# First raw-semaphore version of a fused two-layer pre-norm graph network kernel: three streamed passes over the adjacency, with degree, normalisation and residual stages on five engines

A Trainium2 kernel in raw Bass, reviewed for correctness before it was run.

## The reference

~~~python
import numpy as np
import jax
import jax.numpy as jnp
def _softmax(x, axis=-1):
    return jax.nn.softmax(x, axis=axis)
def _gelu(x):
    return jax.nn.gelu(x, approximate=True)
def _silu(x):
    return jax.nn.silu(x)
def _sigmoid(x):
    return jax.nn.sigmoid(x)
def _layernorm(x, axis=-1, eps=1e-5):
    m = jnp.mean(x, axis=axis, keepdims=True)
    v = jnp.var(x, axis=axis, keepdims=True)
    return (x - m) / jnp.sqrt(v + eps)
def _scatter_add(tgt, idx, src, axis=0):
    return tgt.at[idx].add(src)
def _segment_sum(src, seg, n):
    return jax.ops.segment_sum(src, seg, n)
kernel_name = 'mk_adj_preln_d2_adj_128_b20718'
def setup_inputs(seed: int = 0):
    np.random.seed(seed)
    _w = jnp.asarray
    def _rec_inputs():
        import jax
        import jax.numpy as jnp
        _gk = jax.random.key(seed)
        x = -0.0005207 + 1.001 * jax.random.normal(jax.random.fold_in(_gk, 1), (8192, 128), jnp.float32)
        _a = jax.random.bernoulli(jax.random.fold_in(_gk, 2), 0.000488281, (8192, 8192))
        _a = jnp.logical_or(_a, jnp.swapaxes(_a, -1, -2))
        _a = jnp.logical_or(_a, jnp.eye(8192, dtype=bool))
        _af = _a.astype(jnp.float32)
        adj = _af
        return x, adj
    x, adj = _rec_inputs()
    def _L0_gnn_setup():
        import jax, jax.numpy as jnp
        import numpy as np
        N = 16384
        U = 128
        AVG_DEGREE = 32
        key = jax.random.key(seed)
        kx, ka, kw = jax.random.split(key, 3)
        x = jax.random.normal(kx, (N, U), dtype=jnp.float32)
        adj = (jax.random.uniform(ka, (N, N)) < AVG_DEGREE / N).astype(jnp.float32)
        W = jax.random.normal(kw, (U, U), dtype=jnp.float32) * 0.05
        b = jnp.zeros((U,), dtype=jnp.float32)
        return {'x': x, 'adj': adj, 'W': W, 'b': b}
    _L0_gnn_all = _L0_gnn_setup()
    _L0_gnn_in = {k: v for k, v in _L0_gnn_all.items() if k in ('W', 'b', )}
    del _L0_gnn_all
    def _L1_gnn_setup():
        import jax, jax.numpy as jnp
        import numpy as np
        N = 8192
        D_IN = 128
        D_OUT = 128
        key = jax.random.key(seed)
        k1, k2, k3, k4 = jax.random.split(key, 4)
        x = jax.random.normal(k1, (N, D_IN), dtype=jnp.float32)
        adj = jax.random.uniform(k2, (N, N), dtype=jnp.float32)
        W = jax.random.normal(k3, (D_OUT, D_IN), dtype=jnp.float32) * (1.0 / np.sqrt(D_IN))
        b = jax.random.normal(k4, (D_OUT,), dtype=jnp.float32) * 0.01
        return {'x': x, 'adj': adj, 'W': W, 'b': b}
    _L1_gnn_all = _L1_gnn_setup()
    _L1_gnn_in = {k: v for k, v in _L1_gnn_all.items() if k in ('W', 'b', )}
    del _L1_gnn_all
    return {
        "x": x,
        "adj": adj,
        "L0_gnn_W": _L0_gnn_in["W"],
        "L0_gnn_b": _L0_gnn_in["b"],
        "L1_gnn_W": _L1_gnn_in["W"],
        "L1_gnn_b": _L1_gnn_in["b"],
    }
def reference(x, adj, L0_gnn_W, L0_gnn_b, L1_gnn_W, L1_gnn_b):
    import jax
    import jax.numpy as jnp
    def _L0_gnn_ref(x, adj, W, b):
        import jax, jax.numpy as jnp
        import numpy as np
        N = 16384
        U = 128
        AVG_DEGREE = 32
        adj = jax.lax.stop_gradient(adj)
        neigh1 = adj @ x
        x1 = jax.nn.swish(neigh1 @ W + b)
        neigh2 = adj @ x1
        x2 = jax.nn.swish(neigh2 @ W + b)
        return x2
    def _L1_gnn_ref(x, adj, W, b):
        import jax, jax.numpy as jnp
        import numpy as np
        N = 8192
        D_IN = 128
        D_OUT = 128
        a_hat = adj + jnp.eye(adj.shape[0], dtype=adj.dtype)
        d_inv_sqrt = jnp.sum(a_hat, axis=1) ** (-0.5)
        a_norm = a_hat * d_inv_sqrt[:, None] * d_inv_sqrt[None, :]
        out = a_norm @ x
        out = out @ W.T + b
        return out
    h = jnp.maximum(_layernorm(x, axis=-1), 0.0)
    x = x + _L0_gnn_ref(h, adj, L0_gnn_W, L0_gnn_b)
    h = jnp.maximum(_layernorm(x, axis=-1), 0.0)
    x = x + _L1_gnn_ref(h, adj, L1_gnn_W, L1_gnn_b)
    return x
_drawn_inputs = setup_inputs
def setup_inputs(seed=0):
    import zlib
    import numpy as np
    out = dict(_drawn_inputs(seed))
    spreads = {'L0_gnn_b': (0.0, 0.1)}
    factors = {'L1_gnn_b': 25.821}
    for name, (base, spread) in spreads.items():
        noise = np.random.default_rng([zlib.crc32(name.encode()), seed]).standard_normal(out[name].shape)
        drawn = base * np.exp(spread * noise) if base else spread * noise
        out[name] = jnp.asarray(drawn.astype(out[name].dtype))
    for name, factor in factors.items():
        out[name] = (out[name] * factor).astype(out[name].dtype)
    return out
~~~

## The kernel

A first version; none has passed the check yet.

The kernel streams the transposed adjacency three times through a four-slot ring and accumulates each 512-node chunk of neighbour sums in PSUM over 64 matmuls. Pass 0 also reduces the tiles on VectorE to get degrees. Passes 0 and 1 apply the shared weight and swish, and pass 1 adds the residual and prepares the second normalised features scaled by the inverse square-root degree. Pass 2 adds the self loop through an identity matmul, projects, rescales and adds bias and residual. Each engine runs its own stream with hand-counted semaphores, with the first turn peeled and the rest in a loop.

~~~python
import numpy as np
import concourse.bass as bass
from concourse import mybir
from contextlib import ExitStack
F32 = mybir.dt.float32
I32 = mybir.dt.int32
ALU = mybir.AluOpType
ACT = mybir.ActivationFunctionType
AX = mybir.AxisListType
P = 128
N = 8192
D = 128
NB = N // P
CW = 512
CB = CW // P
NC = N // CW
TB = 4
TC = NB // TB
RING = 4
EPS = 1e-5
RSQRT_STEPS = 14
MAGIC = float(0x5F3759DF)
HUGE = 3e38
def rsqrt(nc, dve, v, r, a, step, call):
    count = [RSQRT_STEPS * call]
    def link(ins):
        ins.then_inc(step, 1)
        count[0] = count[0] + 1
        dve.wait_ge(step, count[0])
    link(nc.vector.tensor_scalar(r.bitcast(I32), v.bitcast(I32), 1, None, ALU.logical_shift_right))
    link(nc.vector.tensor_scalar(r.bitcast(I32), r.bitcast(I32), -1.0, MAGIC, ALU.mult, ALU.add))
    for _ in range(3):
        link(nc.vector.tensor_tensor(a, r, r, ALU.mult))
        link(nc.vector.tensor_tensor(a, a, v, ALU.mult))
        link(nc.vector.tensor_scalar(a, a, -0.5, 1.5, ALU.mult, ALU.add))
        link(nc.vector.tensor_tensor(r, r, a, ALU.mult))
def program(nc, x, adj, w0, b0, w1t, b1, out):
    adj_t = adj.rearrange("(t p) n -> t p n", p=P)
    x_v = x.rearrange("(j p) d -> p j d", p=P)
    out_v = out.rearrange("(j p) d -> p j d", p=P)
    ctx = ExitStack()
    with ctx:
        def sb(name, shape, dt=F32):
            return ctx.enter_context(nc.sbuf_tensor(name, shape, dt))
        def pb(name):
            return ctx.enter_context(nc.psum_tensor(name, [P, CW], F32))
        def sem(name):
            return ctx.enter_context(nc.semaphore(name))
        xn_dram = nc.dram_tensor("xn_scratch", [N, D], F32, kind="Internal").ap()
        xn_v = xn_dram.rearrange("(j p) d -> p j d", p=P)
        node_a = sb("node_a", [P, NB * D])
        node_b = sb("node_b", [P, NB * D])
        ring = sb("ring", [P, RING * TB * CW])
        w_sb = sb("w_sb", [P, 2 * D])
        b_sb = sb("b_sb", [P, 2 * D])
        ident = sb("ident", [P, P])
        ones = sb("ones", [P, P])
        stats = sb("stats", [P, NB * 6])
        mv = sb("mv", [P, NB * 2])
        var = sb("var", [P, NB])
        rstd = sb("rstd", [P, NB])
        tmp = sb("tmp", [P, NB])
        nmr = sb("nmr", [P, NB])
        deg = sb("deg", [P, NB])
        dinv = sb("dinv", [P, NB])
        degacc = sb("degacc", [P, 2 * CW])
        degtile = sb("degtile", [P, CW])
        own = sb("own", [P, 2 * CW])
        nT = sb("nT", [P, 2 * CW])
        zb = sb("zb", [P, CW])
        sig = sb("sig", [P, CW])
        xch = sb("xch", [P, 2 * CW])
        xnew = sb("xnew", [P, 2 * CW])
        neigh_ps = [pb("neigh0_ps"), pb("neigh1_ps")]
        z_ps = pb("z_ps")
        misc_ps = pb("misc_ps")
        x_in, w_in = sem("x_in"), sem("w_in")
        tile_in = [sem(f"tile_in{s}") for s in range(RING)]
        consts_set, ident_zero = sem("consts_set"), sem("ident_zero")
        stat_done, aggr_done, var_done, newton = sem("stat_done"), sem("aggr_done"), sem("var_done"), sem("newton")
        nmr_done = sem("nmr_done")
        h_ready = sem("h_ready")
        tile_mm = sem("tile_mm")
        tile_red = sem("tile_red")
        neigh_done, nT_ready, z_done = sem("neigh_done"), sem("nT_ready"), sem("z_done")
        degacc_done, dcol_done, deg_done, dinv_done = sem("degacc_done"), sem("dcol_done"), sem("deg_done"), sem("dinv_done")
        degstep = sem("degstep")
        zb_ready, sig_ready, node_ready = sem("zb_ready"), sem("sig_ready"), sem("node_ready")
        xch_in = [sem("xch_in0"), sem("xch_in1")]
        own_ready = sem("own_ready")
        xb_ready = sem("xb_ready")
        xn_ready, xn_out = sem("xn_ready"), [sem("xn_out0"), sem("xn_out1")]
        stats_ready = sem("stats_ready")
        out_ready, out_done = sem("out_ready"), [sem("out_done0"), sem("out_done1")]
        sdone = sem("sdone")
        def blocks(buf, first, n):
            return buf[:, bass.ds(first * D, n * D)]
        def b3(ap):
            return ap.rearrange("p (j d) -> p j d", d=D)
        def bias(which):
            return b_sb[:, which * D:(which + 1) * D].unsqueeze(1).to_broadcast([P, CB, D])
        def chunks(eng, body):
            body(0, True)
            with eng.Fori(1, NC // 2) as turn:
                body(turn, False)
        block = ctx.enter_context(nc.Block())
        @block.sync
        def _(sp):
            for q in range(4):
                sp.dma_start(b3(node_b[:, q * 16 * D:(q + 1) * 16 * D]), x_v[:, q * 16:(q + 1) * 16, :]).then_inc(x_in, 16)
                if q == 0:
                    sp.dma_start(w_sb[:, 0:D], w0).then_inc(w_in, 16)
                    sp.dma_start(w_sb[:, D:2 * D], w1t).then_inc(w_in, 16)
                    sp.dma_start(b_sb[:, 0:D], b0.to_broadcast([P, D])).then_inc(w_in, 16)
                    sp.dma_start(b_sb[:, D:2 * D], b1.to_broadcast([P, D])).then_inc(w_in, 16)
            def load_pass(p):
                def body(turn, first):
                    for par in range(2):
                        c = turn * 2 + par
                        t = c + NC * p
                        for i in range(TC):
                            g = t * TC + i
                            if not (p == 0 and first and par == 0 and i < RING):
                                sp.wait_ge(tile_mm, g - RING + 1)
                                if p == 0:
                                    sp.wait_ge(tile_red, g - RING + 1)
                            sp.dma_start(ring[:, (i % RING) * TB * CW:(i % RING + 1) * TB * CW],
                                         adj_t[bass.ds(c * TC + i, 1), :, :].rearrange("o p n -> p (o n)")
                                         ).then_inc(tile_in[i % RING], 16)
                chunks(sp, body)
            for p in range(3):
                load_pass(p)
        @block.gpsimd
        def _(pool):
            nc.gpsimd.memset(ident[:, :], 0.0).then_inc(ident_zero, 1)
            pool.wait_ge(ident_zero, 1)
            nc.gpsimd.affine_select(out=ident[:, :], in_=ident[:, :], compare_op=ALU.not_equal, fill=1.0, base=0,
                                    pattern=[[-1, P]], channel_multiplier=1).then_inc(consts_set, 1)
            for p, src in ((1, x_v), (2, xn_v)):
                def body(turn, first):
                    for par in range(2):
                        c = turn * 2 + par
                        if p == 1 and not first:
                            pool.wait_ge(xn_ready, c - 1)
                        if p == 2:
                            pool.wait_ge(*((xn_ready, NC - 1 + par) if first else (xb_ready, c - 1)))
                        if p == 2:
                            for s in range(2):
                                if first and par == 0:
                                    pool.wait_ge(xn_out[s], 16 * NC // 2)
                        pool.dma_start(b3(xch[:, par * CW:(par + 1) * CW]), src[:, bass.ds(c * CB, CB), :]
                                       ).then_inc(xch_in[par], 16)
                        if p == 2:
                            if first:
                                pool.wait_ge(node_ready, 2 * NC)
                            else:
                                pool.wait_ge(neigh_done, c - 1)
                            nc.gpsimd.tensor_copy(own[:, par * CW:(par + 1) * CW], blocks(node_a, c * CB, CB)).then_inc(own_ready, 1)
                chunks(pool, body)
        @block.tensor
        def _(pe):
            pe.wait_ge(consts_set, 2)
            pe.wait_ge(w_in, 64)
            def project(t, par, p, first=False):
                pe.wait_ge(nT_ready, t + 1)
                if not first:
                    pe.wait_ge(zb_ready, t)
                w = w_sb[:, 0:D] if p < 2 else w_sb[:, D:2 * D]
                for b in range(CB):
                    last = nc.tensor.matmul(z_ps[:, b * D:(b + 1) * D], nT[:, par * CW + b * P:par * CW + (b + 1) * P], w,
                                            start=True, stop=True)
                last.then_inc(z_done, 1)
                if p == 0:
                    pe.wait_ge(degacc_done, t + 1)
                    if not first:
                        pe.wait_ge(deg_done, t)
                    for b in range(CB):
                        last = nc.tensor.matmul(misc_ps[:, b:b + 1], degacc[:, par * CW + b * P:par * CW + (b + 1) * P],
                                                ones[:, 0:1], start=True, stop=True)
                    last.then_inc(dcol_done, 1)
            for p in range(3):
                h = node_b if p == 1 else node_a
                def body(turn, first):
                    for par in range(2):
                        c = turn * 2 + par
                        t = c + NC * p
                        for i in range(TC):
                            pe.wait_ge(tile_in[i % RING], 16 * (t * (TC // RING) + i // RING + 1))
                            if p == 0 and first and par == 0 and i % 4 == 0:
                                pe.wait_ge(h_ready, i // 4 + 1)
                            if p > 0 and first and par == 0:
                                pe.wait_ge(node_ready, NC * (p - 1) + i + 1)
                            for q in range(TB):
                                j = i * TB + q
                                rhs = ring[:, ((i % RING) * TB + q) * CW:((i % RING) * TB + q + 1) * CW]
                                last = nc.tensor.matmul(neigh_ps[par][:, :], h[:, j * D:(j + 1) * D], rhs,
                                                        start=(j == 0), stop=(j == NB - 1 and p < 2))
                            last.then_inc(tile_mm, 1)
                            if i == 1 and not (first and par == 0 and p == 0):
                                project(t - 1, 1 - par, p - 1 if first and par == 0 else p, first and p == 0)
                        if p == 2:
                            pe.wait_ge(own_ready, c + 1)
                            for b in range(CB):
                                o = par * CW + b * D
                                last = nc.tensor.matmul(neigh_ps[par][:, b * P:(b + 1) * P], own[:, o:o + D], ident[:, :],
                                                        start=False, stop=(b == CB - 1))
                            last.then_inc(neigh_done, 1)
                chunks(pe, body)
            project(3 * NC - 1, 1, 2)
        @block.scalar
        def _(act):
            for j in range(NB):
                if j % 16 == 0:
                    act.wait_ge(nmr_done, j // 16 + 1)
                last = nc.scalar.activation(node_a[:, j * D:(j + 1) * D], node_b[:, j * D:(j + 1) * D], ACT.Relu,
                                            bias=nmr[:, j:j + 1], scale=rstd[:, j:j + 1])
                if j % 16 == 15:
                    last.then_inc(h_ready, 1)
            def finish(t, c, par, p):
                act.wait_ge(*((neigh_done, c + 1) if p == 2 else (tile_mm, TC * (t + 1))))
                nc.scalar.copy(nT[:, par * CW:(par + 1) * CW], neigh_ps[par][:, :]).then_inc(nT_ready, 1)
                if p < 2:
                    act.wait_ge(zb_ready, t + 1)
                    nc.scalar.activation(sig[:, :], zb[:, :], ACT.Sigmoid).then_inc(sig_ready, 1)
                if p == 1:
                    act.wait_ge(stats_ready, c + 1)
                    for b in range(CB):
                        last = nc.scalar.activation(blocks(node_a, c * CB + b, 1), xnew[:, par * CW + b * D:par * CW + (b + 1) * D],
                                                    ACT.Relu, bias=nmr[:, b:b + 1], scale=rstd[:, b:b + 1])
                    last.then_inc(node_ready, 1)
                    act.wait_ge(xn_ready, c + 1)
                    act.dma_start(xn_v[:, bass.ds(c * CB, CB), :], b3(xnew[:, par * CW:(par + 1) * CW])).then_inc(xn_out[par], 16)
                if p == 2:
                    act.wait_ge(out_ready, c + 1)
                    act.dma_start(out_v[:, bass.ds(c * CB, CB), :], b3(xnew[:, par * CW:(par + 1) * CW])).then_inc(out_done[par], 16)
            for p in range(3):
                def body(turn, first):
                    for par in range(2):
                        c = turn * 2 + par
                        finish(c + NC * p, c, par, p)
                chunks(act, body)
            for par in range(2):
                act.wait_ge(out_done[par], 16 * NC // 2)
        @block.vector
        def _(dve):
            nc.vector.memset(ones[:, :], 1.0).then_inc(consts_set, 1)
            dve.wait_ge(consts_set, 1)
            call = 0
            for q in range(4):
                dve.wait_ge(x_in, 16 * (q + 1))
                for j in range(q * 16, q * 16 + 16):
                    last = nc.vector.bn_stats(stats[:, j * 6:j * 6 + 6], node_b[:, j * D:(j + 1) * D])
                last.then_inc(stat_done, 1)
                dve.wait_ge(stat_done, q + 1)
                for j in range(q * 16, q * 16 + 16):
                    last = nc.vector.bn_aggr(mv[:, j * 2:j * 2 + 2], stats[:, j * 6:j * 6 + 6])
                last.then_inc(aggr_done, 1)
                dve.wait_ge(aggr_done, q + 1)
                mq = mv[:, q * 32:q * 32 + 32].rearrange("p (j s) -> p j s", s=2)
                s = slice(q * 16, q * 16 + 16)
                nc.vector.tensor_scalar(var[:, s], mq[:, :, 1], EPS, None, ALU.add).then_inc(var_done, 1)
                dve.wait_ge(var_done, q + 1)
                rsqrt(nc, dve, var[:, s], rstd[:, s], tmp[:, s], newton, call)
                call += 1
                nc.vector.scalar_tensor_tensor(nmr[:, s], mq[:, :, 0], -1.0, rstd[:, s], ALU.mult, ALU.mult).then_inc(nmr_done, 1)
            def finish(t, c, par, p, first):
                zb3, z3 = b3(zb[:, :]), b3(z_ps[:, :])
                dve.wait_ge(z_done, t + 1)
                if p == 0:
                    nc.vector.tensor_tensor(zb3, z3, bias(0), ALU.add).then_inc(zb_ready, 1)
                    dve.wait_ge(dcol_done, t + 1)
                    nc.vector.tensor_scalar(deg[:, bass.ds(c * CB, CB)], misc_ps[:, 0:CB], 1.0, None, ALU.add).then_inc(deg_done, 1)
                    dve.wait_ge(sig_ready, t + 1)
                    nc.vector.tensor_tensor(blocks(node_b, c * CB, CB), zb[:, :], sig[:, :], ALU.mult).then_inc(node_ready, 1)
                if p == 1:
                    x_c, xn = xch[:, par * CW:(par + 1) * CW], xnew[:, par * CW:(par + 1) * CW]
                    nc.vector.tensor_tensor(zb3, z3, bias(0), ALU.add).then_inc(zb_ready, 1)
                    dve.wait_ge(sig_ready, t + 1)
                    nc.vector.tensor_tensor(zb[:, :], zb[:, :], sig[:, :], ALU.mult).then_inc(sdone, 1)
                    dve.wait_ge(sdone, t - NC + 1)
                    dve.wait_ge(xch_in[par], 16 * (turn_of(c, par) + 1))
                    if not first:
                        dve.wait_ge(xn_out[par], 16 * turn_of(c, par))
                        dve.wait_ge(node_ready, NC + c - 1)
                    nc.vector.tensor_tensor(xn, x_c, zb[:, :], ALU.add).then_inc(xn_ready, 1)
                    dve.wait_ge(xn_ready, c + 1)
                    for b in range(CB):
                        last = nc.vector.bn_stats(stats[:, b * 6:b * 6 + 6], xn[:, b * D:(b + 1) * D])
                    last.then_inc(stat_done, 1)
                    dve.wait_ge(stat_done, 4 + c + 1)
                    for b in range(CB):
                        last = nc.vector.bn_aggr(mv[:, b * 2:b * 2 + 2], stats[:, b * 6:b * 6 + 6])
                    last.then_inc(aggr_done, 1)
                    dve.wait_ge(aggr_done, 4 + c + 1)
                    mq = mv[:, 0:2 * CB].rearrange("p (j s) -> p j s", s=2)
                    nc.vector.tensor_scalar(var[:, 0:CB], mq[:, :, 1], EPS, None, ALU.add).then_inc(var_done, 1)
                    dve.wait_ge(var_done, 4 + c + 1)
                    if not (first and par == 0):
                        dve.wait_ge(node_ready, NC + c)
                    rsqrt(nc, dve, var[:, 0:CB], rstd[:, 0:CB], tmp[:, 0:CB], newton, c + 5)
                    nc.vector.tensor_tensor(rstd[:, 0:CB], rstd[:, 0:CB], dinv[:, bass.ds(c * CB, CB)], ALU.mult).then_inc(nmr_done, 1)
                    dve.wait_ge(nmr_done, 4 + c + 1)
                    nc.vector.scalar_tensor_tensor(nmr[:, 0:CB], mq[:, :, 0], -1.0, rstd[:, 0:CB], ALU.mult, ALU.mult).then_inc(stats_ready, 1)
                if p == 2:
                    x_c, o = xch[:, par * CW:(par + 1) * CW], xnew[:, par * CW:(par + 1) * CW]
                    dd = dinv[:, bass.ds(c * CB, CB)].unsqueeze(2).to_broadcast([P, CB, D])
                    nc.vector.tensor_tensor(zb3, z3, dd, ALU.mult).then_inc(zb_ready, 1)
                    dve.wait_ge(zb_ready, t + 1)
                    dve.wait_ge(xch_in[par], 16 * (NC // 2 + turn_of(c, par) + 1))
                    if first:
                        dve.wait_ge(xn_out[par], 16 * (NC // 2))
                    else:
                        dve.wait_ge(out_done[par], 16 * turn_of(c, par))
                    nc.vector.tensor_tensor(b3(o), b3(x_c), bias(1), ALU.add).then_inc(xb_ready, 1)
                    dve.wait_ge(xb_ready, c + 1)
                    nc.vector.tensor_tensor(o, o, zb[:, :], ALU.add).then_inc(out_ready, 1)
            def turn_of(c, par):
                return turn_now[0]
            turn_now = [0]
            for p in range(3):
                def body(turn, first):
                    turn_now[0] = turn
                    for par in range(2):
                        c = turn * 2 + par
                        t = c + NC * p
                        if p == 0:
                            acc = degacc[:, par * CW:(par + 1) * CW]
                            for i in range(TC):
                                g = t * TC + i
                                dve.wait_ge(tile_in[i % RING], 16 * (t * (TC // RING) + i // RING + 1))
                                if i == 0 and not first:
                                    dve.wait_ge(dcol_done, t - 1)
                                til = ring[:, (i % RING) * TB * CW:(i % RING + 1) * TB * CW].rearrange("p (q n) -> p n q", q=TB)
                                nc.vector.tensor_reduce(acc if i == 0 else degtile[:, :], til, AX.X, ALU.add).then_inc(tile_red, 1)
                                dve.wait_ge(tile_red, g + 1)
                                if i > 0:
                                    last = nc.vector.tensor_tensor(acc, acc, degtile[:, :], ALU.add)
                                    last.then_inc(degacc_done if i == TC - 1 else degstep, 1)
                                    if i < TC - 1:
                                        dve.wait_ge(degstep, t * (TC - 2) + i)
                        finish(t, c, par, p, first)
                chunks(dve, body)
                if p == 0:
                    dve.wait_ge(deg_done, NC)
                    rsqrt(nc, dve, deg[:, :], dinv[:, :], tmp[:, :], newton, 4)
                    nc.vector.tensor_tensor(dinv[:, :], dinv[:, :], deg[:, :], ALU.mult).then_inc(dinv_done, 1)
                    dve.wait_ge(dinv_done, 1)
                    nc.vector.reciprocal(dinv[:, :], dinv[:, :]).then_inc(dinv_done, 1)
                    nc.vector.tensor_scalar(tmp[:, :], deg[:, :], 0.0, HUGE, ALU.is_lt, ALU.mult).then_inc(dinv_done, 1)
                    dve.wait_ge(dinv_done, 3)
                    nc.vector.tensor_scalar(tmp[:, :], tmp[:, :], HUGE, None, ALU.mult).then_inc(dinv_done, 1)
                    dve.wait_ge(dinv_done, 4)
                    nc.vector.tensor_tensor(tmp[:, :], tmp[:, :], tmp[:, :], ALU.subtract).then_inc(dinv_done, 1)
                    dve.wait_ge(dinv_done, 5)
                    nc.vector.tensor_tensor(dinv[:, :], dinv[:, :], tmp[:, :], ALU.add).then_inc(dinv_done, 1)
                    dve.wait_ge(dinv_done, 6)
def kernel(x, adj, L0_gnn_W, L0_gnn_b, L1_gnn_W, L1_gnn_b):
    import concourse.bacc as bacc
    from concourse.bass_utils import run_bass_kernel_spmd
    nc = bacc.Bacc("TRN2", target_bir_lowering=False, num_devices=1)
    tiles = np.asarray(adj).reshape(NC, CW, TC, TB, P).transpose(0, 2, 4, 3, 1)
    arrays = {
        "x": np.ascontiguousarray(x),
        "adj": np.ascontiguousarray(tiles).reshape(NC * TC * P, TB * CW),
        "w0": np.ascontiguousarray(L0_gnn_W),
        "b0": np.ascontiguousarray(L0_gnn_b).reshape(1, D),
        "w1t": np.ascontiguousarray(np.asarray(L1_gnn_W).T),
        "b1": np.ascontiguousarray(L1_gnn_b).reshape(1, D),
    }
    args = [nc.dram_tensor(k, a.shape, mybir.dt.from_np(a.dtype), kind="ExternalInput").ap() for k, a in arrays.items()]
    out = nc.dram_tensor("out", (N, D), F32, kind="ExternalOutput").ap()
    program(nc, *args, out)
    r = run_bass_kernel_spmd(nc, [arrays], core_ids=[0])
    return r.results[0]["out"]
~~~

## The check

The check is the build for the chip, then a run in the instruction-level simulator with its race detector on. The run must end, and the outputs must be finite and agree with the reference within bounds. The ways it can end:

A. it passes
B. a data race: two accesses to the same memory (SBUF, PSUM or DRAM) that nothing orders, a PSUM bank conflict among them
C. a semaphore race: a wait that different increments can meet, or an increment or clear that is not ordered with a wait and can change what the wait sees
D. deadlock or hang: instructions wait on each other for ever, whether the build finds the cycle, the simulator stops, or the run times out
E. NaN or inf turns up in an output or on the way
F. wrong values: finite, but they differ from the reference by more than the check allows
G. a read of memory that was never written or still holds another tile's data, or an access out of bounds
H. the build refuses the kernel: no space, an operand or instruction that the hardware rules do not allow, or a check of the builder such as low-precision accumulation
I. the chip stops the program with an error

## The review, before the run

**Start-up semaphores (least trust).** `consts_set` has two producers that nothing orders. They are the Pool `affine_select` and the VectorE `memset(ones...)`, each adding 1.
- PE waits for 2, which needs both and is sound.
- VectorE runs `dve.wait_ge(consts_set, 1)`, and either increment alone can meet it. VectorE never reads `ones`, so no data is damaged, but the wait is ambiguous.

`x_in` has the same shape. SP issues four x loads, each `.then_inc(x_in, 16)`, with no wait between them. VectorE then waits `16 * (q + 1)` and reads quarter q of `node_b`.
- The Trainium skill's "DMA: Bandwidth & Descriptors" says that a DMA's 16 increments come from engines that finish independently, and that in-flight transfers sharing a semaphore can fill each other's count.
- The value 16 therefore does not prove that quarter 0 has landed. The value 64 would prove all four.
- `w_in` is waited only at its full 64, and `tile_in`, `xch_in`, `xn_out` and `out_done` are split by slot or parity. `x_in` is the exception.

**Ring reuse across the pass 0 to pass 1 boundary.** In pass 0 a ring slot has two readers, PE and VectorE. SP waits for both, but the second wait is under `if p == 0: sp.wait_ge(tile_red, g - RING + 1)`.
- Tile g=256 is the first of pass 1 and overwrites the slot of tile 252. SP waits only for `tile_mm` >= 253.
- SP's last `tile_red` wait was at g=255, for 252, which covers tiles 0..251.
- PE next joins VectorE's reductions in `project(15)`, through `degacc_done` 16. That comes after tile 257's matmuls.
- Loads 256..259 are therefore unordered against the `tensor_reduce` reads of tiles 252..255. This is a real data race, but it comes about 256 tiles into the run, long after the start-up waits.

**Other buffers, checked safe.**
- `neigh_ps[par]`: `project(t)` waits `nT_ready` t+1 before PE reuses that bank for t+2.
- `z_ps` is guarded by `zb_ready` t, and `misc_ps` by `deg_done` t. The four PSUM tensors are one bank each.
- Single-matmul groups sharing `z_ps` or `misc_ps` each start and stop, so a later start loses no partial sum. The identity matmuls in pass 2 use `start=False` on columns already written.
- `nT[par]` is rewritten only after the `tile_mm` or `neigh_done` value of t+2, which follows `project(t)`.
- `degacc[par]` waits `dcol_done` t-1. `degstep` adds 14 per chunk and is waited as `t * (TC - 2) + i`.
- `xch[par]` waits for chunk c-2, with the boundary case `NC - 1 + par`. `xn_scratch` is read only after both `xn_out` reach 128.
- `own[par]` waits `neigh_done` c-1.
- `node_ready` has two producers, but ACT's pass-1 increments follow PE's wait for 16.
- `newton` has 14 steps per call, with calls 0..3, then 4, then c+5. `nmr_done`, `stat_done` and `aggr_done` start pass 1 at 4, as the waits assume.
- `mv` and `rstd` in pass 1 are ordered through ACT's `sig_ready` and `node_ready`.
- `b_sb` is covered transitively by PE's `w_in` wait.
- `zb` in pass 2 is read by the last add and rewritten by the next chunk with no self-wait. This is a write after a read on one engine, and it is ordered through the other engines: the add raises `out_ready`, ACT waits for it before its next `nT_ready`, PE waits for that before `z_done`, and VectorE waits for `z_done` before it rewrites `zb`.

**Deadlock.** VectorE's `finish(t)` needs PE to reach tile 1 of chunk t+1. Its four ring loads wait only for reductions already done and for PE's matmuls of chunk t, which come earlier on PE. In pass 2, chunk 0, `project(31)` runs at i==1 while the `node_ready` 32 wait comes at i==15. Pool's waits trail by two chunks, except at chunk 0 of pass 2, where `xn_out` 128 and `node_ready` 32 need the chunk just before. No cycle found.

**Values.** The tile layout gives `adj[c*CW+n, (i*TB+q)*P+p]`, which matches the matmul. Degree adds 1 for the self loop. Scaling by a positive `dinv` commutes with Relu. The fp32 rounding of the magic constant is removed by three Newton steps. The sign-guard terms are zero for positive degrees. SBUF use is well under the limit.

The kernel should not pass. The open question is whether the start-up semaphore ambiguity or the ring race is reported. The start-up waits come first in time.

A 0.04, B 0.36, C 0.47, D 0.04, E 0.01, F 0.02, G 0.02, H 0.03, I 0.01

Forecast: C

## The result

The version failed with a semaphore race.

~~~text
SemaphoreRace: Pool (I-1261) increments semaphore 106:consts_set from 1 to 2 and is not ordered after DVE (I-2906)'s wait for it >= 1, which can be met by DVE (I-2904) (incremented it to 1) and also by this update: on hardware the wait may pass after either.
~~~

## The repair

A later version passed the same check. Against the failing version:

~~~diff
--- before.py
+++ after.py
@@ -19,14 +19,17 @@
 RING = 4
 EPS = 1e-5
 RSQRT_STEPS = 14
+SCALE_STEPS = 5 + RSQRT_STEPS
 MAGIC = float(0x5F3759DF)
 HUGE = 3e38
-def rsqrt(nc, dve, v, r, a, step, call):
-    count = [RSQRT_STEPS * call]
+def chain(dve, step, start):
+    count = [start]
     def link(ins):
         ins.then_inc(step, 1)
         count[0] = count[0] + 1
         dve.wait_ge(step, count[0])
+    return link
+def rsqrt(nc, link, v, r, a):
     link(nc.vector.tensor_scalar(r.bitcast(I32), v.bitcast(I32), 1, None, ALU.logical_shift_right))
     link(nc.vector.tensor_scalar(r.bitcast(I32), r.bitcast(I32), -1.0, MAGIC, ALU.mult, ALU.add))
     for _ in range(3):
@@ -34,6 +37,15 @@
         link(nc.vector.tensor_tensor(a, a, v, ALU.mult))
         link(nc.vector.tensor_scalar(a, a, -0.5, 1.5, ALU.mult, ALU.add))
         link(nc.vector.tensor_tensor(r, r, a, ALU.mult))
+def norm_scales(nc, link, stats, total, var, rstd, tmp):
+    st = stats.rearrange("p (j s) -> p j s", s=6)
+    tot = total.rearrange("p (j s) -> p j s", s=2)
+    link(nc.vector.tensor_tensor(tot, st[:, :, 1:3], st[:, :, 4:6], ALU.add))
+    link(nc.vector.tensor_tensor(tmp, st[:, :, 1], st[:, :, 4], ALU.subtract))
+    link(nc.vector.scalar_tensor_tensor(tmp, tmp, 0.25, tmp, ALU.mult, ALU.mult))
+    link(nc.vector.scalar_tensor_tensor(var, tot[:, :, 1], 1.0 / D, tmp, ALU.mult, ALU.add))
+    link(nc.vector.tensor_scalar(var, var, EPS, None, ALU.add))
+    rsqrt(nc, link, var, rstd, tmp)
 def program(nc, x, adj, w0, b0, w1t, b1, out):
     adj_t = adj.rearrange("(t p) n -> t p n", p=P)
     x_v = x.rearrange("(j p) d -> p j d", p=P)
@@ -74,10 +86,10 @@
         neigh_ps = [pb("neigh0_ps"), pb("neigh1_ps")]
         z_ps = pb("z_ps")
         misc_ps = pb("misc_ps")
-        x_in, w_in = sem("x_in"), sem("w_in")
+        x_in, w_in = [sem(f"x_in{q}") for q in range(4)], sem("w_in")
         tile_in = [sem(f"tile_in{s}") for s in range(RING)]
         consts_set, ident_zero = sem("consts_set"), sem("ident_zero")
-        stat_done, aggr_done, var_done, newton = sem("stat_done"), sem("aggr_done"), sem("var_done"), sem("newton")
+        stat_done, scale_step, dinv_step = sem("stat_done"), sem("scale_step"), sem("dinv_step")
         nmr_done = sem("nmr_done")
         h_ready = sem("h_ready")
         tile_mm = sem("tile_mm")
@@ -107,7 +119,7 @@
         @block.sync
         def _(sp):
             for q in range(4):
-                sp.dma_start(b3(node_b[:, q * 16 * D:(q + 1) * 16 * D]), x_v[:, q * 16:(q + 1) * 16, :]).then_inc(x_in, 16)
+                sp.dma_start(b3(node_b[:, q * 16 * D:(q + 1) * 16 * D]), x_v[:, q * 16:(q + 1) * 16, :]).then_inc(x_in[q], 16)
                 if q == 0:
                     sp.dma_start(w_sb[:, 0:D], w0).then_inc(w_in, 16)
                     sp.dma_start(w_sb[:, D:2 * D], w1t).then_inc(w_in, 16)
@@ -122,7 +134,7 @@
                             g = t * TC + i
                             if not (p == 0 and first and par == 0 and i < RING):
                                 sp.wait_ge(tile_mm, g - RING + 1)
-                                if p == 0:
+                                if p == 0 or (p == 1 and first and par == 0 and i < RING):
                                     sp.wait_ge(tile_red, g - RING + 1)
                             sp.dma_start(ring[:, (i % RING) * TB * CW:(i % RING + 1) * TB * CW],
                                          adj_t[bass.ds(c * TC + i, 1), :, :].rearrange("o p n -> p (o n)")
@@ -244,25 +256,17 @@
         @block.vector
         def _(dve):
             nc.vector.memset(ones[:, :], 1.0).then_inc(consts_set, 1)
-            dve.wait_ge(consts_set, 1)
-            call = 0
             for q in range(4):
-                dve.wait_ge(x_in, 16 * (q + 1))
+                dve.wait_ge(x_in[q], 16)
                 for j in range(q * 16, q * 16 + 16):
                     last = nc.vector.bn_stats(stats[:, j * 6:j * 6 + 6], node_b[:, j * D:(j + 1) * D])
                 last.then_inc(stat_done, 1)
                 dve.wait_ge(stat_done, q + 1)
-                for j in range(q * 16, q * 16 + 16):
-                    last = nc.vector.bn_aggr(mv[:, j * 2:j * 2 + 2], stats[:, j * 6:j * 6 + 6])
-                last.then_inc(aggr_done, 1)
-                dve.wait_ge(aggr_done, q + 1)
+                s = slice(q * 16, q * 16 + 16)
+                norm_scales(nc, chain(dve, scale_step, SCALE_STEPS * q), stats[:, q * 96:q * 96 + 96], mv[:, q * 32:q * 32 + 32],
+                            var[:, s], rstd[:, s], tmp[:, s])
                 mq = mv[:, q * 32:q * 32 + 32].rearrange("p (j s) -> p j s", s=2)
-                s = slice(q * 16, q * 16 + 16)
-                nc.vector.tensor_scalar(var[:, s], mq[:, :, 1], EPS, None, ALU.add).then_inc(var_done, 1)
-                dve.wait_ge(var_done, q + 1)
-                rsqrt(nc, dve, var[:, s], rstd[:, s], tmp[:, s], newton, call)
-                call += 1
-                nc.vector.scalar_tensor_tensor(nmr[:, s], mq[:, :, 0], -1.0, rstd[:, s], ALU.mult, ALU.mult).then_inc(nmr_done, 1)
+                nc.vector.scalar_tensor_tensor(nmr[:, s], mq[:, :, 0], -0.5, rstd[:, s], ALU.mult, ALU.mult).then_inc(nmr_done, 1)
             def finish(t, c, par, p, first):
                 zb3, z3 = b3(zb[:, :]), b3(z_ps[:, :])
                 dve.wait_ge(z_done, t + 1)
@@ -288,19 +292,14 @@
                         last = nc.vector.bn_stats(stats[:, b * 6:b * 6 + 6], xn[:, b * D:(b + 1) * D])
                     last.then_inc(stat_done, 1)
                     dve.wait_ge(stat_done, 4 + c + 1)
-                    for b in range(CB):
-                        last = nc.vector.bn_aggr(mv[:, b * 2:b * 2 + 2], stats[:, b * 6:b * 6 + 6])
-                    last.then_inc(aggr_done, 1)
-                    dve.wait_ge(aggr_done, 4 + c + 1)
-                    mq = mv[:, 0:2 * CB].rearrange("p (j s) -> p j s", s=2)
-                    nc.vector.tensor_scalar(var[:, 0:CB], mq[:, :, 1], EPS, None, ALU.add).then_inc(var_done, 1)
-                    dve.wait_ge(var_done, 4 + c + 1)
                     if not (first and par == 0):
                         dve.wait_ge(node_ready, NC + c)
-                    rsqrt(nc, dve, var[:, 0:CB], rstd[:, 0:CB], tmp[:, 0:CB], newton, c + 5)
+                    norm_scales(nc, chain(dve, scale_step, (c + 4) * SCALE_STEPS), stats[:, 0:6 * CB], mv[:, 0:2 * CB],
+                                var[:, 0:CB], rstd[:, 0:CB], tmp[:, 0:CB])
+                    mq = mv[:, 0:2 * CB].rearrange("p (j s) -> p j s", s=2)
                     nc.vector.tensor_tensor(rstd[:, 0:CB], rstd[:, 0:CB], dinv[:, bass.ds(c * CB, CB)], ALU.mult).then_inc(nmr_done, 1)
                     dve.wait_ge(nmr_done, 4 + c + 1)
-                    nc.vector.scalar_tensor_tensor(nmr[:, 0:CB], mq[:, :, 0], -1.0, rstd[:, 0:CB], ALU.mult, ALU.mult).then_inc(stats_ready, 1)
+                    nc.vector.scalar_tensor_tensor(nmr[:, 0:CB], mq[:, :, 0], -0.5, rstd[:, 0:CB], ALU.mult, ALU.mult).then_inc(stats_ready, 1)
                 if p == 2:
                     x_c, o = xch[:, par * CW:(par + 1) * CW], xnew[:, par * CW:(par + 1) * CW]
                     dd = dinv[:, bass.ds(c * CB, CB)].unsqueeze(2).to_broadcast([P, CB, D])
@@ -342,7 +341,7 @@
                 chunks(dve, body)
                 if p == 0:
                     dve.wait_ge(deg_done, NC)
-                    rsqrt(nc, dve, deg[:, :], dinv[:, :], tmp[:, :], newton, 4)
+                    rsqrt(nc, chain(dve, dinv_step, 0), deg[:, :], dinv[:, :], tmp[:, :])
                     nc.vector.tensor_tensor(dinv[:, :], dinv[:, :], deg[:, :], ALU.mult).then_inc(dinv_done, 1)
                     dve.wait_ge(dinv_done, 1)
                     nc.vector.reciprocal(dinv[:, :], dinv[:, :]).then_inc(dinv_done, 1)
~~~

## Which parts matter

Each of these was run through the same check:

- only the part of the repair at lines 125 to 125 (from `if p == 0:`) of the failing version: failed with a semaphore race, as before
- the repair without its part at lines 125 to 125 (from `if p == 0:`) of the failing version: failed with a data race ("RaceCondition: Single-core race (core 0) / WRITE(ring) without proper synchronization with prior op READ(ring) which is DVE instruction #679, but this WRITE is only synchronized with DVE instructions through #677. The current op is SDMA packets on HWDGE queue of SP (qSPDynamicHW) engines 0,1,2,3,4,5,6,7,8,9,10,11,12,13,14,15 (#261 on engine 0). / Prior Instruction I-3614 : DVE TensorReduce wait:S[tile_in0]>=R[DVE_tmp_3611] out=[dt.float32@degtile_set:[[512, 128], [1, 512]]] in=[dt.float32@ring_set:[[8192, 128], [1, 512], [512, 4]]] op=AluOpType.add axis=")

## Why

**The fault.** `consts_set` is raised by two engines that nothing orders:
- Pool raises it after building `ident`, in `affine_select(...).then_inc(consts_set, 1)`.
- VectorE raises it in `nc.vector.memset(ones[:, :], 1.0).then_inc(consts_set, 1)`.

The next VectorE line is `dve.wait_ge(consts_set, 1)`. Whichever engine finishes first takes the count to 1, so either increment can satisfy that wait.

**How the message arises.** In the simulated run the VectorE memset (I-2904) took the count to 1, and the VectorE wait (I-2906) could pass on it. Pool's increment (I-1261) then took the count from 1 to 2. Pool waits only on its own `ident_zero` before that instruction, so nothing puts it after the VectorE wait. With Pool first, the same wait would pass before the memset had finished. The tool reports that ambiguity. PE's `pe.wait_ge(consts_set, 2)` is not ambiguous, because it needs both increments.

**What removes it.** The repair deletes `dve.wait_ge(consts_set, 1)`. This is a cure. VectorE writes `ones` once and never reads it. The only reader is PE's degree matmul, which is covered by the wait for 2. No wait that one increment alone can meet remains on this semaphore.

No run tried the deletion alone. Two runs narrow the matter:
- The ring line alone failed as before, so it has nothing to do with this message.
- The repair without the ring line no longer stopped at a semaphore race, so the remaining parts clear it. Among them the deletion is the only one that touches `consts_set`.

**A second fault behind the first.** The repair without its ring line failed with a data race on `ring`. Pass 0 loads 16 × 16 = 256 tiles, numbered 0 to 255. At its last load, g=255, SP waits for `tile_red` >= 252, which covers tiles 0 to 251. Load 256 opens pass 1 and overwrites slot 0, last used by tile 252 (252 = 15·16 + 12, and 12 % 4 = 0). It waits only for `tile_mm` >= 253, because the `tile_red` wait sits under `if p == 0:`.

The report fits this count. Its reader is a `TensorReduce` into `degtile` that waited on `tile_in0`. It is two VectorE instructions past the last synchronised one, and one add stands between consecutive reductions.

The new condition extends the wait to the first four loads of pass 1. Those wait for `tile_red` 253 to 256, which covers tiles 252 to 255. Later loads follow on the same SP stream. This too is a cure, and the passing version needs it.

**The other lines.**
- Splitting `x_in` into four semaphores removes a sharing that the skill page on DMA warns about: a wait for 16 can be filled from several transfers in flight. No run shows whether the check would have reported it (not run).
- `norm_scales` replaces `bn_aggr` by explicit arithmetic on the `bn_stats` fields. The mean factor becomes -0.5 because the two half means are now summed.
- `newton` is split into `scale_step` and `dinv_step`.

The last two have nothing to do with the printed message. Whether the check needed either of them is not settled by the evidence.

## On a chip

Read from the code, the reported ambiguity would do no harm: VectorE uses nothing that its wait guards, and PE, the only engine that reads the finished `ones` and `ident`, waits for both increments. The ring race behind it could let a new adjacency tile overwrite one still being reduced and corrupt the degrees. That too rests on the code and the second tool message, not on a chip run.

## The review in hindsight

The review was right in letter and place. The deciding step was to list both producers of `consts_set` and compare each wait with the increments that could meet it: "VectorE runs `dve.wait_ge(consts_set, 1)`, and either increment alone can meet it." It cleared PE's wait for 2 by the same test. It also noted that VectorE never reads `ones`, which is why the wait could be deleted without losing an ordering that VectorE needs.

Its ring analysis was borne out by the run that left that line out. The count of `tile_red` >= 252 at g=255, and the claim that load 256 overwrites the slot of tile 252 without a wait on VectorE, both fit the reported reader on `tile_in0`.

Choosing between two faults it held to be real, it argued that the start-up waits come first in time. The order of the reports agrees with that.

Its warning on `x_in` matches a line of the repair, but no run shows that the check would have objected to it.

## What to carry to other kernels

For every semaphore with more than one producer, list the increments and ask of each wait whether different subsets of them can reach its value. Here the wait for the full total of 2 needed both increments, while a smaller wait can pass without the increment it was meant for unless the increments are ordered. Before deleting such a wait, check that it guards no later read, write or DMA of its engine and that no other engine's ordering runs through it.

When a streamed buffer loses a reader at a phase boundary, the first loads of the next phase must still wait for that reader's last uses. Count them over one full ring depth. The first race reported may hide another, so keep looking after one is found.
